# A change to a kernel

A Trainium2 kernel in raw Bass. Each change is traced through the code before it is run; then its result is given, and at the end why.

## The inputs

From the reference program:

~~~python
kernel_name = 'mk_perceiver_d1_seqx_r8_4dff60'
~~~

The reference program's inputs, by name, type and shape:

~~~text
x: float32 [64, 64, 128]
ctx_1024: float32 [64, 128, 128]
L0_xattn_Wq: float32 [128, 128]
L0_xattn_bq: float32 [128]
L0_xattn_Wk: float32 [128, 128]
L0_xattn_bk: float32 [128]
L0_xattn_Wv: float32 [128, 128]
L0_xattn_bv: float32 [128]
L0_xattn_Wo: float32 [128, 128]
L0_xattn_bo: float32 [128]
L0_xattn_gamma: float32 [128]
L0_xattn_beta: float32 [128]
L0_attn_Wq: float32 [128, 128]
L0_attn_bq: float32 [128]
L0_attn_Wk: float32 [128, 128]
L0_attn_bk: float32 [128]
L0_attn_Wv: float32 [128, 128]
L0_attn_bv: float32 [128]
L0_attn_Wo: float32 [128, 128]
L0_attn_bo: float32 [128]
L0_ffn_shared_w1: float32 [512, 128]
L0_ffn_shared_w2: float32 [128, 512]
L0_ffn_experts_w1: float32 [8, 512, 128]
L0_ffn_experts_w2: float32 [8, 128, 512]
L0_ffn_gate_w: float32 [8, 128]
~~~

## The kernel

This version passes the check below. Parts that the changes do not touch are left out, as marked.

~~~python
import numpy as np
import concourse.bass as bass
from concourse import mybir
from contextlib import ExitStack
F32 = mybir.dt.float32
F16 = mybir.dt.float16
BF16 = mybir.dt.bfloat16
U32 = mybir.dt.uint32
I32 = mybir.dt.int32
ALU = mybir.AluOpType
ACT = mybir.ActivationFunctionType
AX = mybir.AxisListType
B, S, SK, D = 64, 64, 128, 128
HEADS = 16
HD = D // HEADS
P = 128
EPS = 1e-5
E, HID = 8, 512
XSCALE = float(HD) ** -0.5
ASCALE = float(D) ** -0.5
MASKED = -1e30
CONSTS = 53
NT = B * S // P
HALVES = 16
PAIRS = 2
CB = 4
UNITS = 8
VW = 2 * HD + 1
# ... lines 29 to 35 stand in the diff
GT = 4
FG = NT // GT
AHEAD = 3
EARLY = 2
BEFORE = 6
# ... lines 41 to 44 left out
T = B * S
# ... lines 46 to 53 left out
ROWS = ["xbq", "xbk", "xbv", "xbo", "abq", "abk", "abv", "abo", "gamma", "beta"]
MATS = ["xWq", "xWk", "xWv", "xWo", "aWq", "aWk", "aWv", "aWo"]
# ... lines 56 to 77 left out
SLOT_OF = {n: s for n, s, _, _ in MISC}
# ... lines 79 to 82 left out
        return isinstance(h, int) and h in PART_AT
    return valid(h)
def need(eng, sem, value):
    if not isinstance(value, int) or value > 0:
        eng.wait_ge(sem, value)
def perceiver(nc, x, ctx, mats, rows, sw1, sw2, ew1, ew2, gate_w, out):
    es = ExitStack()
    with es:
        def sb(name, shape, dt=F32):
            return es.enter_context(nc.sbuf_tensor(name, shape, dt))
        def sem(name):
            return es.enter_context(nc.semaphore(name))
# ... lines 95 to 97 left out
        x_all = sb("x_all", [P, NT, D])
        x2T = sb("x2T", [P, HL, NT * P], F16)
        rows_of = sb("rows_of", [P, NT, 2, ROW])
        ident = sb("ident", [P, P])
        neg_ident = sb("neg_ident", [P, P], BF16)
        busy = sb("busy", [P, 512], BF16)
# ... lines 104 to 107 left out
        row_in = sb("row_in", [len(ROWS), D])
        vec = sb("vec", [P, len(ROWS) + E])
        bcast = sb("bcast", [P, 4, D])
        gate_in = sb("gate_in", [E, D])
# ... lines 112 to 115 left out
        before = sb("before", [P, P], F16)
# ... lines 117 to 138 left out
        either = sb("either", [P, NT, E], F16)
# ... lines 140 to 162 left out
        WT = asb("WT", [P, len(MATS), D])
        ctx_in = asb("ctx_in", [P, 2, CB, D])
        xn = asb("xn", [P, 2, D])
        xnT_sb = asb("xnT_sb", [P, 2 * P])
        cT = [asb(f"cT{r}", [P, CB * SK]) for r in range(2)]
        q_parts = asb("q_parts", [P, HL, CB * S], F16)
        k_parts = asb("k_parts", [P, HL, CB * SK], F16)
        Qs = [asb(f"Qs{r}", [P, HEADS, CB, S], F16) for r in range(2)]
        Ks = [asb(f"Ks{r}", [P, HEADS, SK], F16) for r in range(2)]
# ... lines 172 to 175 left out
        mat_in = p32[:, :, :].rearrange("p a (m d) -> p (a m) d", d=D)
# ... lines 177 to 201 left out
        h_hi = [sb(f"h_hi{r}", [P, U_N], F16) for r in range(RING)]
        h_lo = [sb(f"h_lo{r}", [P, U_N], F16) for r in range(RING)]
        row_info = [sb(f"row_info{r}", [P, BT, 2]) for r in range(LB)]
        xT = [sb(f"xT{r}", [P, HL, BR], F16) for r in range(LB)]
        y_sb = [sb(f"y_sb{r}", [P, BT, D]) for r in range(RING)]
# ... lines 207 to 219 stand in the diff
        U_ps = bank[0:4]
        Y_ps = bank[4:6]
        R_ps = X_ps[0]
        x_mats_in, a_mats_in = sem("x_mats_in"), sem("a_mats_in")
        rows_in, x_in, ctx_loaded = sem("rows_in"), sem("x_in"), sem("ctx_loaded")
        w_loaded = [sem(f"w_loaded{r}") for r in range(4)]
        gate_loaded, gate_split = sem("gate_loaded"), sem("gate_split")
        consts_pool = sem("consts_pool")
        setup_pe, setup_ev, setup_dve = sem("setup_pe"), sem("setup_ev"), sem("setup_dve")
        mm = {n: sem(f"mm_{n}") for n in SLOT_OF}
        ev = {n: sem(f"ev_{n}") for n in SLOT_OF}
        m_done, max_done = sem("m_done"), sem("max_done")
        t_done, exp_done = sem("t_done"), sem("exp_done")
        v_done, norm_done, norm_step = sem("v_done"), sem("norm_done"), sem("norm_step")
        p_hi_done, p_lo_dve, p_lo_pool = sem("p_hi_done"), sem("p_lo_dve"), sem("p_lo_pool")
        q_hi_ready, k_hi_ready, v_hi_ready = sem("q_hi_ready"), sem("k_hi_ready"), sem("v_hi_ready")
        q_written, k_written, stacked = sem("q_written"), sem("k_written"), sem("stacked")
        zeroed = sem("zeroed")
        LN = ["x", "y", "x1", "x2"]
        stat = {n: sem(f"stat_{n}") for n in LN}
        vpe_done = {n: sem(f"vpe_{n}") for n in LN}
        rstd_done = {n: sem(f"rstd_{n}") for n in LN}
        normed = {n: sem(f"normed_{n}") for n in LN}
        xb_done, yg_done, x1_done, x1b_done = sem("xb_done"), sem("yg_done"), sem("x1_done"), sem("x1b_done")
        x2_done = ev["z"]
        sm_max, nbias_done, p2_done, rrs_done = sem("sm_max"), sem("nbias_done"), sem("p2_done"), sem("rrs_done")
        x2_hi_done, x2T_in, rows_copied = sem("x2_hi_done"), sem("x2T_in"), sem("rows_copied")
        wt_pe, wt_hi, wt_lo = sem("wt_pe"), sem("wt_hi"), sem("wt_lo")
        top_done, gate_step, gate_exp = sem("top_done"), sem("gate_step"), sem("gate_exp")
        u_done, silu_done, hhi_done, hlo_done = sem("u_done"), sem("silu_done"), sem("hhi_done"), sem("hlo_done")
        d_done, y_done = sem("d_done"), sem("y_done")
        picked, placed, padded = sem("picked"), sem("placed"), sem("padded")
        table, tables_ready = sem("table"), sem("tables_ready")
        row_step, rows_full, block_seen = sem("row_step"), sem("rows_full"), sem("block_seen")
        listed_done = sem("listed_done")
        loaded = [sem(f"loaded{r}") for r in range(LB)]
        scattered = [sem(f"scattered{r}") for r in range(RING)]
        yt_loaded = [sem(f"yt_loaded{g}") for g in range(FG)]
        yt_summed, odd_summed, routed_added = sem("yt_summed"), sem("odd_summed"), sem("routed_added")
        stored = sem("stored")
        block = es.enter_context(nc.Block())
        x_v = x.rearrange("(t two) s d -> (two s) t d", two=2)
        out_v = out.rearrange("(t two) s d -> (two s) t d", two=2)
        ctx_v = ctx.rearrange("b k d -> k b d")
        def two_tiles(h):
            return slice(2 * h, 2 * h + 2) if isinstance(h, int) else bass.ds(h * 2, 2)
        def one_tile(h, t):
# ... lines 267 to 273 stand in the diff
                step(h, h % 2)
            with eng.Fori(2, LOOPED // 2) as i:
                step(i * 2, 0)
                step(i * 2 + 1, 1)
            for h in range(LOOPED, HALVES + 2):
                step(h, h % 2)
        def beside(h):
            return PART_AT.get(h) if isinstance(h, int) else None
        def weights_at(h, s):
            n = h * UNITS + s - WEIGHTS_FROM if isinstance(h, int) else -1
# ... lines 284 to 294 left out
        def low_part(eng, h, s):
            eng.wait_ge(p_hi_done, UNITS * h + s + 1)
            need(eng, v_done, UNITS * h + s - 3)
            eng.tensor_tensor(p_lo[:, s % 4, :], p32[:, s % 2, :], p_hi[:, s % 4, :],
                              ALU.subtract).then_inc(low_of(h, s)[0], 1)
        def bank_free(eng, name, h):
            at = [n for n, *_ in MISC].index(name)
            own = MISC[at][3]
            for back in list(range(at - 1, -1, -1)) + list(range(len(MISC) - 1, at, -1)):
                n, _, rel, b = MISC[back]
                hh = h + rel - (1 if back > at else 0)
# ... lines 306 to 311 stand in the diff
        def _(sp):
            def load_mats(first, loaded_sem):
                for n in range(first, first + 4):
                    sp.dma_start(mat_in[:, n, :], mats[n]).then_inc(loaded_sem, 16)
            def load_x(h):
                tiles = two_tiles(h)
# ... lines 318 to 342 stand in the diff
                need(sp, ctx_loaded, 16 * h)
                sp.dma_start(ctx_in[:, r, :, :],
                             ctx_v[:, batches, :]).then_inc(ctx_loaded, 16)
            def x2_rows(h):
                sp.wait_ge(rows_full, h + 1)
                need(sp, x2T_in, 32 * h)
                need(sp, rows_copied, 16 * h)
                for t in range(2 * h, 2 * h + 2):
                    sp.dma_start_transpose(x2T[:, :, t * P:t * P + P], rows_of[:, t, 0, 0:D].bitcast(F16)).then_inc(x2T_in, 16)
# ... lines 352 to 360 left out
            def turn(h, r):
                if valid(h + 2):
                    load_x(h + 2)
                if valid(h + 1):
                    load_ctx(h + 1, 1 - r)
                write_parts(h, r)
                if valid(h - 5):
                    x2_rows(h - 5)
# ... lines 369 to 376 stand in the diff
                turn(h, h % 2)
            for n in range(4):
                load_weight(n)
            for h in range(HALVES - 2, HALVES + 3):
# ... lines 381 to 386 left out
            sp.wait_ge(consts_pool, CONSTS)
# ... lines 388 to 396 left out
            def fetch(i):
                for b in range(LB):
# ... lines 399 to 402 left out
                    sp.dma_start_transpose(xT[b][:, :, :], listed[bass.ds(first, BR), 0:D].bitcast(F16)).then_inc(loaded[b], 16)
# ... lines 404 to 413 left out
            for g in range(FG):
# ... lines 415 to 418 left out
                sp.dma_start(out_v[:, tiles, :], x_all[:, tiles, :]).then_inc(stored, 16)
            sp.wait_ge(stored, 16 * FG)
        @block.gpsimd
        def _(pool):
            pool.dma_start(gate_in[:, :], gate_w).then_inc(gate_loaded, 16)
            pool.memset(ident[:, :], 0.0).then_inc(consts_pool, 1)
            pool.memset(causal[:, :], 0.0).then_inc(consts_pool, 1)
            pool.wait_ge(consts_pool, 2)
# ... lines 427 to 433 left out
            pool.memset(minus_half[:, :], -0.5).then_inc(consts_pool, 1)
            pool.memset(eps2[:, :], EPS).then_inc(consts_pool, 1)
            def root(n, h):
                i = LN.index(n)
                pool.wait_ge(stat[n], h * 4 + 4)
                need(pool, normed[n], h * 2)
                pool.tensor_tensor(vpe[:, i, :], mv[:, i, :, 1], eps2[:, :], ALU.add).then_inc(vpe_done[n], 1)
                pool.wait_ge(vpe_done[n], h + 1)
                pool.tensor_tensor(rstd[:, i, :], vpe[:, i, :], minus_half[:, :], ALU.pow).then_inc(rstd_done[n], 1)
            def send(part, m):
# ... lines 444 to 447 left out
                if t == t0:
                    pool.wait_ge(placed, 2 * part + 1 + n)
# ... lines 450 to 454 left out
            def step(h, r):
                for s in range(UNITS):
# ... lines 457 to 461 left out
                    if s == 4 and valid(h - 1):
                        root("y", h - 1)
                        pool.wait_ge(normed["y"], (h - 1) * 2 + 2)
                        pool.tensor_tensor(yg[:, :, :], yn[:, :, :],
                                           bcast[:, 2:3, :].broadcast_to([P, 2, D]), ALU.mult).then_inc(yg_done, 1)
# ... lines 467 to 470 left out
                        pool.tensor_tensor(x1[1 - r][:, :, :], yg[:, :, :], xb[:, :, :], ALU.add).then_inc(x1_done, 1)
                    if s == 5 and valid(h - 1):
                        root("x1", h - 1)
                        pool.wait_ge(x1_done, h)
                        pool.tensor_tensor(x1b[1 - r][:, :, :], x1[1 - r][:, :, :],
                                           bcast[:, 1:2, :].broadcast_to([P, 2, D]), ALU.add).then_inc(x1b_done, 1)
                    if s == 0 and valid(h - 3):
                        root("x2", h - 3)
                    if s == 7 and valid(h):
                        pool.wait_ge(x_in, (h + 1) * 16)
                        need(pool, x1_done, h)
                        pool.tensor_tensor(xb[:, :, :], x_all[:, two_tiles(h), :],
# ... lines 483 to 489 stand in the diff
                for e in range(E):
                    pool.memset(iota8[:, e:e + 1], float(e)).then_inc(consts_pool, 1)
                    pool.memset(region[:, e:e + 1], float(e * REGION)).then_inc(consts_pool, 1)
                    pool.memset(upto[:, e, 0:e + 1], 1.0).then_inc(consts_pool, 1)
                    if e < E - 1:
                        pool.memset(upto[:, e, e + 1:E], 0.0).then_inc(consts_pool, 1)
                pool.memset(ones16[:, :], 1.0).then_inc(consts_pool, 1)
                pool.memset(padding[:, :, :], 0.0).then_inc(consts_pool, 1)
                pool.memset(before[:, :], 1.0).then_inc(consts_pool, 1)
                pool.iota(block_no_i[:, :], pattern=[[1, BLOCKS + 1]], base=0, channel_multiplier=0).then_inc(consts_pool, 1)
                pool.iota(fills_i[:, :], pattern=[[BR, T // BR]], base=0, channel_multiplier=0).then_inc(consts_pool, 1)
                for n in range(2):
                    pool.iota(rows_of[:, :, n, D:D + 1].bitcast(I32), pattern=[[P, NT], [0, 1]], base=n * T,
                              channel_multiplier=1).then_inc(consts_pool, 1)
                pool.wait_ge(consts_pool, CONSTS - 4)
                pool.affine_select(out=before[:, :], in_=before[:, :], compare_op=ALU.is_gt, fill=0.0, base=0,
                                   pattern=[[1, P]], channel_multiplier=-1).then_inc(consts_pool, 1)
# ... lines 507 to 515 stand in the diff
            def scatter(i):
                for b in range(LB):
                    pool.wait_ge(y_done, i * LB + BEFORE + b + 1)
                    need(pool, block_seen, i * LB + b)
                    pool.tensor_tensor(wait_mark[:, :], eps2[:, 0:1], eps2[:, 0:1], ALU.add).then_inc(block_seen, 1)
# ... lines 521 to 526 left out
            with pool.Fori(1, BLOCKS // LB) as i:
                scatter(i)
            for g in range(0, FG, 2):
                pool.wait_ge(yt_loaded[g], 32)
                pool.tensor_tensor(yt[g][:, 0, :, :], yt[g][:, 0, :, :], yt[g][:, 1, :, :],
# ... lines 532 to 551 stand in the diff
            def weights_hi(n):
                act.wait_ge(wt_pe, n + 1)
                dst = (W1_hi, W2_hi)[n % 2]
                act.activation(dst[:, n // 2 * HID:n // 2 * HID + HID], W_ps[n % 4][:, :], ACT.Copy, scale=WSCALE).then_inc(wt_hi, 1)
            def second_weight(part):
                tiles = slice(*PARTS[part])
                act.wait_ge(gate_step, GATE_STEPS * part + 1)
                act.activation(second_exp[:, tiles], gates[:, tiles, 0], ACT.Exp).then_inc(gate_exp, 1)
            def evacuate(name, h, dst, src, func=ACT.Copy, **kw):
                act.wait_ge(mm[name], h + 1)
                act.activation(dst, src, func, **kw).then_inc(ev[name], 1)
            def step(h, r):
                f, a, b, c, d = h + 2, h + 1, h - 1, h - 2, h - 3
                for s in range(UNITS):
# ... lines 566 to 573 left out
                    if valid(h):
                        act.wait_ge(exp_done, u + 1)
                        need(act, v_done, u - 3)
                        act.activation(p_hi[:, s % 4, :], p32[:, s % 2, :], ACT.Copy).then_inc(p_hi_done, 1)
                    if s == 0 and valid(f):
                        need(act, mm["q"], f)
                        evacuate("xnT", f, xnT_sb[:, :], XB["xnT"][:, 0:2 * P])
                    if s == 0 and valid(c):
                        act.wait_ge(mm["qk"], c + 1)
                        need(act, mm["s"], c)
                        act.activation(QT[:, :], XB["qk"][:, 0:2 * P], ACT.Identity, bias=col("abq"))
                        act.activation(KT[:, :], XB["qk"][:, 2 * P:4 * P], ACT.Identity, bias=col("abk")).then_inc(ev["qk"], 1)
                    if s == 1 and valid(c):
                        need(act, mm["z"], c)
# ... lines 588 to 594 stand in the diff
                        need(act, mm["y"], b)
                        evacuate("oT", b, OT[:, :], XB["oT"][:, 0:2 * P])
                    if s == 3 and valid(f):
                        need(act, mm["v"], f - 1)
                        evacuate("ctxT", f, cT[r][:, :], XB["ctxT"][:, :])
                    if s == 3 and valid(c):
                        act.wait_ge(nbias_done, c + 1)
                        need(act, mm["pT"], c)
                        for t in range(2):
                            act.activation(P2[:, t, :], sm[:, t, :], ACT.Exp, bias=nbias[:, t:t + 1], scale=ASCALE,
                                           accum_out=rs[:, t:t + 1]).then_inc(p2_done, 1)
                    if s == 3 and valid(d):
                        act.wait_ge(normed["x2"], 2 * d + 2)
                        act.activation(rows_of[:, two_tiles(d), 0, 0:D // 2].bitcast(F16), x2n[:, :, :], ACT.Copy).then_inc(x2_hi_done, 1)
                    if s == 4 and valid(f):
                        act.wait_ge(mm["k"], f + 1)
                        need(act, k_written, 32 * f)
                        act.activation(k_parts[:, 0, :], XB["k"][:, :], ACT.Identity, bias=col("xbk")).then_inc(k_hi_ready, 1)
# ... lines 613 to 615 left out
                    if s == 5 and valid(a):
                        act.wait_ge(mm["v"], a + 1)
                        need(act, v_done, UNITS * (a - 1))
                        act.activation(V_hi[1 - r][:, :, :, 0:2 * HD].rearrange("p t h w -> p (t h) w"),
                                       XB["v"][:, :].rearrange("p (n w) -> p n w", w=2 * HD), ACT.Copy).then_inc(v_hi_ready, 1)
                    if s == 7 and valid(b):
                        need(act, mm["v2"], b)
                        evacuate("x1T", b, x1T_sb[:, :], XB["x1T"][:, 0:2 * P])
# ... lines 624 to 627 left out
            def unit(n, k):
                act.wait_ge(u_done, n + 1)
                need(act, hlo_done, n - RING + 1)
                act.activation(h32[k % RING][:, :], U_ps[k % RING][:, :], ACT.Silu, scale=1.0 / WSCALE).then_inc(silu_done, 1)
                act.wait_ge(silu_done, n + 1)
                need(act, d_done, n - RING + 1)
                act.activation(h_hi[k % RING][:, :], h32[k % RING][:, :], ACT.Copy).then_inc(hhi_done, 1)
            def routed(i, end):
# ... lines 636 to 642 stand in the diff
            second_weight(LAST)
            for n in range(EARLY * CH, N0):
                unit(n, n)
            routed(0, False)
            with act.Fori(1, BLOCKS // LB - 1) as i:
                routed(i, False)
            routed(BLOCKS // LB - 1, True)
            for n in range(N1, NU):
# ... lines 651 to 664 stand in the diff
                dve.wait_ge(setup_ev, 4)
                dve.wait_ge(setup_pe, 5)
# ... lines 667 to 672 stand in the diff
                dve.memset(scratch[:, 2 * i:2 * i + 1], 0.0)
                for t in range(2):
                    dve.bn_stats(st[:, i, t, :], src[:, t, :]).then_inc(stat[n], 1)
                dve.wait_ge(stat[n], h * 4 + 2)
                dve.memset(scratch[:, 2 * i + 1:2 * i + 2], 0.0)
                for t in range(2):
                    dve.bn_aggr(mv[:, i, t, :], st[:, i, t, :]).then_inc(stat[n], 1)
            def normalise(n, h, src, dst):
                i = LN.index(n)
                dve.wait_ge(rstd_done[n], h + 1)
                dve.wait_ge(stat[n], h * 4 + 4)
                for t in range(2):
                    dve.tensor_scalar(dst[:, t, :], src[:, t, :], mv[:, i, t, 0:1], rstd[:, i, t:t + 1],
                                      ALU.subtract, ALU.mult).then_inc(normed[n], 1)
            def weights_lo(n):
                dve.wait_ge(wt_hi, n + 1)
                part = slice(n // 2 * HID, n // 2 * HID + HID)
                dve.scalar_tensor_tensor((W1_lo, W2_lo)[n % 2][:, part], W_ps[n % 4][:, :], WSCALE, (W1_hi, W2_hi)[n % 2][:, part],
                                         ALU.mult, ALU.subtract).then_inc(wt_lo, 1)
            def route(part, stage):
# ... lines 693 to 697 left out
                if stage == 0:
                    dve.wait_ge(mm["lg"], part + 1)
                    dve.tensor_scalar(lg[:, tiles, :], G_ps[:, t0 * E:t1 * E].rearrange("p (t e) -> p t e", e=E),
                                      1.0 / WSCALE, None, ALU.mult).then_inc(ev["lg"], 1)
                    dve.wait_ge(ev["lg"], part + 1)
                    for t in range(t0, t1):
                        dve.max(top[:, t, :], lg[:, t, :]).then_inc(top_done, 1)
                if stage == 1:
                    dve.wait_ge(top_done, logs + nt)
                    dve.tensor_tensor(gates[:, tiles, 0], top[:, tiles, 1], top[:, tiles, 0], ALU.subtract).then_inc(gate_step, 1)
# ... lines 708 to 711 left out
                if stage == 2:
                    dve.wait_ge(gate_exp, part + 1)
                    dve.tensor_scalar(gates[:, tiles, 1], second_exp[:, tiles], 1.0, None, ALU.add).then_inc(gate_step, 1)
# ... lines 715 to 717 left out
                    dve.tensor_tensor(gates[:, tiles, 1], gates[:, tiles, 0], second_exp[:, tiles], ALU.mult).then_inc(gate_step, 1)
# ... lines 719 to 748 left out
            def normalise_tile(h, p):
# ... lines 750 to 755 left out
                for o in range(2):
                    rows_ = slice(S * o, S * o + S)
# ... lines 758 to 760 left out
            def step(h, r):
                f, a, b, c, d = h + 2, h + 1, h - 1, h - 2, h - 3
                for s in range(UNITS):
                    hm, u = (h, UNITS * h + s + 2)
                    if s >= UNITS - 2:
                        hm = h + 1
# ... lines 767 to 852 left out
            def unit(n, k):
                dve.wait_ge(hhi_done, n + 1)
                need(dve, d_done, n - RING + 1)
                dve.tensor_tensor(h_lo[k % RING][:, :], h32[k % RING][:, :], h_hi[k % RING][:, :],
                                  ALU.subtract).then_inc(hlo_done, 1)
# ... lines 858 to 864 left out
            def shared_out(g):
                dve.wait_ge(d_done, (g + 1) * CH if g < BEFORE else N1 + (g - BEFORE + 1) * CH)
                tiles = x_all[:, g * GT:g * GT + GT, :]
                dve.scalar_tensor_tensor(tiles, Y_ps[g % 2][:, :].rearrange("p (t d) -> p t d", d=D), 1.0 / WSCALE, tiles,
                                         ALU.mult, ALU.add).then_inc(y_done, 1)
            def routed_in(g):
# ... lines 871 to 873 left out
                else:
                    dve.wait_ge(yt_loaded[g], 32)
                    dve.tensor_tensor(buf[:, 0, :, :], buf[:, 0, :, :], buf[:, 1, :, :], ALU.add).then_inc(odd_summed, 1)
# ... lines 877 to 879 left out
                dve.tensor_tensor(tiles, tiles, buf[:, 0, :, :], ALU.add).then_inc(routed_added, 1)
# ... lines 881 to 887 left out
                            else:
                                block_out(i if b else i - 1, (b - 1) % LB)
            def shared_before(first, end):
                for n in range(first, end):
# ... lines 892 to 898 stand in the diff
                route(LAST, stage)
            dve.wait_ge(table, 1)
            dve.tensor_tensor(fill[:, :, :], load[:, :].unsqueeze(2).broadcast_to([1, E, T // BR]),
                              fills[:, :].unsqueeze(1).broadcast_to([1, E, T // BR]), ALU.is_gt).then_inc(table, 1)
            dve.tensor_tensor(pad0[:, :], load[:, :], region[0:1, :], ALU.add).then_inc(tables_ready, 1)
            dve.wait_ge(table, 2)
            dve.tensor_reduce(nblocks[:, :], fill[:, :, :], AX.X, ALU.add).then_inc(table, 1)
            dve.wait_ge(table, 3)
            dve.tensor_tensor(blocks_upto[:, :, :], nblocks[:, :].unsqueeze(1).broadcast_to([1, E, E]), upto[:, :, :],
                              ALU.mult).then_inc(table, 1)
            dve.wait_ge(table, 4)
            dve.tensor_reduce(last_block[:, :], blocks_upto[:, :, :], AX.X, ALU.add).then_inc(table, 1)
            dve.wait_ge(table, 5)
            dve.tensor_tensor(passed[:, :, :], block_no[:, :].unsqueeze(2).broadcast_to([1, BLOCKS + 1, E]),
                              last_block[:, :].unsqueeze(1).broadcast_to([1, BLOCKS + 1, E]), ALU.is_ge).then_inc(table, 1)
            dve.wait_ge(table, 6)
            dve.tensor_reduce(block_expert[:, :], passed[:, :, :], AX.X, ALU.add).then_inc(table, 1)
            dve.tensor_tensor(blocks_passed[:, :, :], passed[:, :, :], nblocks[:, :].unsqueeze(1).broadcast_to([1, BLOCKS + 1, E]),
                              ALU.mult).then_inc(table, 1)
            dve.wait_ge(table, 8)
            dve.tensor_reduce(expert_first[:, :], blocks_passed[:, :, :], AX.X, ALU.add).then_inc(table, 1)
            dve.tensor_scalar(w_col[:, :], block_expert[:, :], float(HID), None, ALU.mult).then_inc(tables_ready, 1)
            dve.wait_ge(table, 9)
            dve.tensor_tensor(block_row[:, :], block_no[:, :], expert_first[:, :], ALU.subtract).then_inc(table, 1)
            dve.wait_ge(table, 10)
            dve.tensor_scalar(expert_first[:, :], block_expert[:, :], float(REGION), None, ALU.mult).then_inc(table, 1)
            dve.wait_ge(table, 11)
            dve.scalar_tensor_tensor(block_row[:, :], block_row[:, :], float(BR), expert_first[:, :], ALU.mult,
                                     ALU.add).then_inc(table, 1)
# ... lines 928 to 940 left out
                    shared_out(BEFORE + (n - N1) // CH - 1)
                for g in adds.get(n, ()):
                    routed_in(g)
            shared_out(FG - 1)
# ... lines 945 to 964 stand in the diff
                pe.wait_ge(setup_ev, 2)
                for n, name in enumerate(("xbo", "abo", "gamma", "beta")):
                    r = ROWS.index(name)
                    last = pe.matmul(T_ps[1][:, n * D:n * D + D], ident[0:nv, r:r + 1].broadcast_to([nv, P]), row_in[:, :],
                                     start=True, stop=True)
                last.then_inc(setup_pe, 1)
                pe.wait_ge(setup_ev, 3)
                for n, (bv, wo) in enumerate((("xbv", "xWo"), ("abv", "aWo"))):
                    c = ROWS.index(bv)
                    last = pe.matmul(PV_ps[0][:, n * D:n * D + D], vec[:, c:c + 1].broadcast_to([P, P]),
# ... lines 975 to 980 stand in the diff
                return WT[:, MATS.index(name), :]
            def shared_bank(name, h, ring):
                x = XB[name]
                if name == "xnT":
                    pe.wait_ge(normed["x"], 2 * h + 2)
                    for t in range(2):
                        last = pe.transpose(x[:, t * P:t * P + P], xn[:, t, :], ident[:, :])
                if name == "ctxT":
                    pe.wait_ge(ctx_loaded, 16 * h + 16)
                    for b in range(CB):
                        last = pe.transpose(x[:, b * P:b * P + P], ctx_in[:, ring, b, :], ident[:, :])
                if name == "q":
                    pe.wait_ge(ev["xnT"], h + 1)
                    last = pe.matmul(x[:, 0:2 * P], W("xWq"), xnT_sb[:, :], start=True, stop=True)
                if name == "k":
                    pe.wait_ge(ev["ctxT"], h + 1)
# ... lines 997 to 1007 left out
                if name == "y":
                    pe.wait_ge(ev["oT"], h + 1)
# ... lines 1010 to 1015 left out
                if name == "qk":
                    pe.wait_ge(ev["x1T"], h + 1)
# ... lines 1018 to 1022 left out
                if name == "s":
                    pe.wait_ge(ev["qk"], h + 1)
# ... lines 1025 to 1037 left out
            def logits(part):
# ... lines 1039 to 1042 left out
                last.then_inc(mm["lg"], 1)
            def ranks(part):
                t0, t1 = PARTS[part]
                pe.wait_ge(picked, 2 * part + 2)
# ... lines 1047 to 1059 left out
                last.then_inc(mm["rank"], 1)
# ... lines 1061 to 1069 left out
            def step(h, r):
                for s in range(UNITS):
                    u = UNITS * h + s
                    if valid(h):
# ... lines 1074 to 1078 left out
                        for n in range(2 * PAIR):
                            pe.matmul(T_ps[s % 2][:, n * P:n * P + P],
                                      m_bf[:, r * UNITS + s, n:n + 1].broadcast_to([P, P]), neg_ident[:, :],
                                      start=(n == 0), stop=False)
                        for n in range(PAIR):
                            hd = PAIR * s + n
                            last = pe.matmul(T_ps[s % 2][:, n * CB * S:n * CB * S + CB * S], Ks[r][:, hd, :],
                                             Qs[r][:, hd, :, :].rearrange("p b q -> p (b q)"),
                                             start=False, stop=(n == PAIR - 1))
                        last.then_inc(t_done, 1)
                    hm, unit_m = (h, s + 2) if s < UNITS - 2 else (h + 1, s + 2 - UNITS)
# ... lines 1090 to 1096 stand in the diff
                            for p in range(PAIRS):
                                last = pe.matmul(M_ps[s % 2][:, (PAIRS * n + p) * P:(PAIRS * n + p) * P + P],
                                                 Qs[rm][:, hd, 2 * p:2 * p + 2, :].rearrange("p b q -> p (b q)"),
                                                 Ks[rm][:, hd, :], start=True, stop=True)
                        last.then_inc(m_done, 1)
                    for back in VALUES_AT[s]:
# ... lines 1103 to 1107 left out
                        if sv == 0:
                            pe.wait_ge(ev["v"], hv + 1)
# ... lines 1110 to 1171 left out
            def routed(i, end):
                for m in range(LB * BU):
# ... lines 1174 to 1178 left out
                    else:
                        routed_up(i, b, q, col[i * LB + b])
                    routed_down(i, m // BU, m % BU, col[i * LB + m // BU])
            def shared_before(first, end):
                for n in range(first, end):
# ... lines 1184 to 1186 left out
                    else:
                        if m == 0:
                            pe.wait_ge(tables_ready, 2)
                        if m % BU == 0:
                            col[m // BU] = weights_of(m // BU)
# ... lines 1192 to 1198 stand in the diff
                shared_up(n)
            shared_before(0, EARLY * CH)
            step(HALVES + 2, 0)
            pe.wait_ge(x2T_in, 32 * HALVES)
            for name in ("x1T", "z"):
                pe.wait_ge(ev[name], HALVES)
# ... lines 1205 to 1234 left out
~~~

## The check

Each version is built for the chip and then run in the instruction-level simulator with its race detector on. The run must end, and the outputs must be finite and agree with the reference within bounds. A version can fail by a data race, a semaphore race, a deadlock, NaN or inf, wrong values, a read of memory that it has not written, or a refusal by the build. The simulator fills memory that was never written with NaN and refuses most reads of bytes that still belong to an earlier tile. The race detector takes semaphore waits and drains, with what follows from them, as order. Queue order serves between TensorE's matmuls and transposes, except in the row-tile case below; on another engine it does not order a compute instruction's write after an earlier compute instruction's read, whatever the distance. It also counts as data races, when nothing orders them, two engines on one PSUM bank and 32-partition quadrant, reads included; two matmuls from different row tiles of one tiling mode into one bank and quadrant; and two Pool instructions in which different Q7 cores both read or both write the same 16 partitions, the cores being counted from each operand's start partition. A wait on an engine's compute instruction covers its earlier compute instructions. Most reads of SBUF or PSUM bytes last written under another tensor's name are refused, padding included.

## Change 1, to the kernel above

~~~diff
--- before.py
+++ after.py
@@ -29,7 +29,7 @@
 NE = E + 1
 CH = HID // P
 RING = 4
-FIRST = -3
+FIRST = -1
 HL = 2
 ROWS_B = 2 * HL * HD
 PAIR = HEADS // UNITS
@@ -207,13 +207,14 @@
         yt = [sb(f"yt{g}", [P, 2, GT, D]) for g in range(FG)]
         listed = nc.dram_tensor("listed", (E * REGION + BR, ROW), F32).ap()
         results = nc.dram_tensor("results", (2 * T, D), F32).ap()
-        q_rows = nc.dram_tensor("q_rows", (2, P, HL, CB * S), F16).ap()
-        k_rows = nc.dram_tensor("k_rows", (2, HL, P, HL, CB * SK), F16).ap()
+        q_rows = nc.dram_tensor("q_rows", (2, HEADS, HL, HD, HL, CB * S), F16).ap()
+        k_rows = nc.dram_tensor("k_rows", (2, HEADS, HL, HD, HL, CB * SK), F16).ap()
         bank = [es.enter_context(nc.psum_tensor(f"bank{n}", [P, 512], F32)) for n in range(8)]
         T_ps = bank[0:2]
         M_ps = bank[2:4]
         PV_ps = bank[4:6]
         X_ps = bank[6:8]
+        CTX0, K0 = bank[5], bank[3]
         XB = {n: X_ps[b] for n, _, _, b in MISC}
         W_ps = bank[2:6]
         G_ps = X_ps[0]
@@ -267,7 +268,8 @@
             return slice(2 * h + t, 2 * h + t + 1) if isinstance(h, int) else bass.ds(h * 2 + t, 1)
         def half_cols(h):
             return slice(2 * P * h, 2 * P * (h + 1)) if isinstance(h, int) else bass.ds(h * (2 * P), 2 * P)
-        def most_steps(eng, step, setup):
+        def most_steps(eng, step, prologue, setup):
+            prologue()
             for h in range(FIRST, 4):
                 if h == 0:
                     setup()
@@ -306,6 +308,14 @@
                 if b == own and runs(n, hh):
                     eng.wait_ge(ev[n], PART_AT[hh] + 1 if n in ONCE else (hh + 1) * (2 if n == "z" else 1))
                     return
+        def stack_keys(eng, r):
+            k_from = k_rows[r].rearrange("h x i a (b k) -> b (x i a) h k", b=CB)
+            for b in range(CB):
+                eng.dma_start(Ks[r][ROWS_B * b:ROWS_B * (b + 1), :, :], k_from[b]).then_inc(stacked, 16)
+        def stack_queries(eng, r):
+            q_from = q_rows[r].rearrange("h x i a (b q) -> b (x i a) h q", b=CB)
+            for b in range(CB):
+                eng.dma_start(Qs[r][ROWS_B * b:ROWS_B * (b + 1), :, b, :], q_from[b]).then_inc(stacked, 16)
         def one(n):
             return slice(n, n + 1) if isinstance(n, int) else bass.ds(n, 1)
         @block.sync
@@ -318,25 +328,24 @@
                 need(sp, x_in, 16 * h)
                 sp.dma_start(x_all[:, tiles, :], x_v[:, tiles, :]).then_inc(x_in, 16)
             def write_parts(h, r):
+                sp.wait_ge(ev["k"], h + 1)
+                for copy in range(HL):
+                    sp.dma_start(k_rows[r, :, copy].rearrange("h i a c -> h i (a c)"),
+                                 k_parts[:, :, :].rearrange("p a c -> p (a c)")).then_inc(k_written, 16)
                 sp.wait_ge(ev["q"], h + 1)
-                sp.dma_start(q_rows[r], q_parts[:, :, :]).then_inc(q_written, 16)
-                sp.wait_ge(ev["k"], h + 1)
+                sp.dma_start(q_rows[r, :, 0].rearrange("h i a c -> h i (a c)"),
+                             q_parts[:, :, :].rearrange("p a c -> p (a c)")).then_inc(q_written, 16)
                 for part in range(HL):
-                    sp.dma_start(k_rows[r, part],
-                                 k_parts[:, part:part + 1, :].broadcast_to([P, HL, CB * SK])).then_inc(k_written, 16)
+                    sp.dma_start(q_rows[r, :, 1, :, part], q_parts[:, 1 - part, :]).then_inc(q_written, 16)
             def stack(h, r):
-                sp.wait_ge(q_written, 16 * h + 16)
                 sp.wait_ge(k_written, 32 * h + 32)
                 need(sp, t_done, UNITS * (h - 1))
-                if not isinstance(h, int) or h < 2:
-                    sp.wait_ge(zeroed, 2)
-                q_from = q_rows[r].rearrange("(h i) l (b q) -> b (i l) h q", i=HD, b=CB)
-                k_from = k_rows[r].rearrange("a (h i) l (b k) -> a b (i l) h k", i=HD, b=CB)
-                for b in range(CB):
-                    for a in range(HL):
-                        rows_ = slice(ROWS_B * b + HL * HD * a, ROWS_B * b + HL * HD * a + HL * HD)
-                        sp.dma_start(Qs[r][rows_, :, b, :], q_from[b]).then_inc(stacked, 16)
-                        sp.dma_start(Ks[r][rows_, :, :], k_from[a, b]).then_inc(stacked, 16)
+                stack_keys(sp, r)
+                if h > 0:
+                    if h < 2:
+                        sp.wait_ge(zeroed, h + 1)
+                    sp.wait_ge(q_written, 48 * h + 48)
+                    stack_queries(sp, r)
             def load_ctx(h, r):
                 batches = slice(CB * h, CB * h + CB) if isinstance(h, int) else bass.ds(h * CB, CB)
                 need(sp, mm["ctxT"], h - 1)
@@ -369,8 +378,6 @@
                 stack(h, r)
             load_x(0)
             load_mats(0, x_mats_in)
-            load_ctx(0, 0)
-            sp.wait_ge(rows_in, 16 * len(ROWS))
             load_mats(4, a_mats_in)
             load_x(1)
             for h in range(HALVES):
@@ -483,7 +490,9 @@
                                            bcast[:, 3:4, :].broadcast_to([P, 2, D]), ALU.add).then_inc(xb_done, 1)
                     for m in range(SENT[h][s] if isinstance(h, int) and h in SENT else 0):
                         send_next()
-            def setup():
+            def prologue():
+                root("x", 0)
+                root("x", 1)
                 for r in range(2):
                     pool.memset(V_hi[r][:, :, :, 2 * HD:VW], 1.0).then_inc(consts_pool, 1)
                     pool.memset(V_lo[r][:, :, :, 2 * HD:VW], 0.0).then_inc(consts_pool, 1)
@@ -507,9 +516,10 @@
                 pool.memset(padding[:, :, D:D + 1].bitcast(I32), NOWHERE).then_inc(consts_pool, 1)
                 pool.tensor_copy(block_no[:, :], block_no_i[:, :]).then_inc(consts_pool, 1)
                 pool.tensor_copy(fills[:, :], fills_i[:, :]).then_inc(consts_pool, 1)
+            def setup():
                 pool.wait_ge(setup_dve, 2)
             pool.wait_ge(consts_pool, 7)
-            most_steps(pool, step, setup)
+            most_steps(pool, step, prologue, setup)
             step(HALVES + 2, 0)
             for _ in range(2 * NT - sum(map(sum, SENT.values()))):
                 send_next()
@@ -532,20 +542,32 @@
                                    ALU.add).then_inc(yt_summed, 1)
         @block.scalar
         def _(act):
+            act.dma_start(ctx_in[:, 0, :, :], ctx_v[:, 0:CB, :]).then_inc(ctx_loaded, 16)
             for n, v in enumerate(rows):
                 act.dma_start(row_in[n:n + 1, :], v.rearrange("(a n) -> a n", a=1)).then_inc(rows_in, 16)
             act.wait_ge(consts_pool, 7)
             act.activation(exp_mark[:, :], eps2[:, 0:1], ACT.Exp)
-            act.wait_ge(setup_pe, 1)
-            act.activation(WT[:, 0:4, :], T_ps[0][:, :], ACT.Copy).then_inc(setup_ev, 1)
-            act.wait_ge(setup_pe, 2)
-            act.activation(vec[:, :], T_ps[1][:, 0:len(ROWS) + E], ACT.Copy).then_inc(setup_ev, 1)
-            act.wait_ge(setup_ev, 2)
-            def setup():
+            def prologue():
+                evacuate("ctxT", 0, cT[0][:, :], CTX0[:, :])
+                act.wait_ge(setup_pe, 1)
+                act.activation(WT[:, 0:4, :], T_ps[0][:, :], ACT.Copy).then_inc(setup_ev, 1)
+                act.wait_ge(setup_pe, 2)
+                act.activation(vec[:, :], T_ps[1][:, 0:len(ROWS) + E], ACT.Copy).then_inc(setup_ev, 1)
+                evacuate("xnT", 0, xnT_sb[:, :], XB["xnT"][:, 0:2 * P])
+                act.wait_ge(setup_ev, 2)
+                act.wait_ge(mm["k"], 1)
+                act.activation(k_parts[:, 0, :], K0[:, :], ACT.Identity, bias=col("xbk")).then_inc(k_hi_ready, 1)
+                act.wait_ge(mm["q"], 1)
+                act.activation(q_parts[:, 0, :], XB["q"][:, 0:2 * P], ACT.Identity, bias=col("xbq")).then_inc(q_hi_ready, 1)
                 act.wait_ge(setup_pe, 3)
                 act.activation(WT[:, 4:8, :], T_ps[0][:, :], ACT.Copy).then_inc(setup_ev, 1)
                 act.wait_ge(setup_pe, 4)
                 act.activation(bcast[:, :, :], T_ps[1][:, :], ACT.Copy).then_inc(setup_ev, 1)
+                act.wait_ge(zeroed, 1)
+                act.wait_ge(q_written, 48)
+                stack_queries(act, 0)
+            def setup():
+                pass
             def col(name):
                 n = ROWS.index(name)
                 return vec[:, n:n + 1]
@@ -588,7 +610,7 @@
                         evacuate("v2", c, V2[:, :, :], XB["v2"][:, 0:2 * P])
                     if s == 2 and valid(f):
                         act.wait_ge(mm["q"], f + 1)
-                        need(act, q_written, 16 * f)
+                        need(act, q_written, 48 * f)
                         act.activation(q_parts[:, 0, :], XB["q"][:, 0:2 * P], ACT.Identity,
                                        bias=col("xbq")).then_inc(q_hi_ready, 1)
                     if s == 2 and valid(b):
@@ -636,7 +658,7 @@
                 for b in range(LB):
                     for q in range(BU):
                         unit(i * (LB * BU) + N0 + b * BU + q, b * BU + q)
-            most_steps(act, step, setup)
+            most_steps(act, step, prologue, setup)
             for n in range(EARLY * CH):
                 unit(n, n)
             step(HALVES + 2, 0)
@@ -651,14 +673,26 @@
                 unit(n, n)
         @block.vector
         def _(dve):
-            for r in range(2):
-                dve.memset(Qs[r][:, :, :, :], 0.0).then_inc(zeroed, 1)
-            dve.wait_ge(consts_pool, 4)
-            dve.memset(busy[:, :], 0.0).then_inc(zeroed, 1)
-            dve.tensor_scalar(neg_ident[:, :], ident[:, :], -1.0, None, ALU.mult).then_inc(setup_dve, 1)
-            def setup():
-                dve.wait_ge(consts_pool, CONSTS)
+            dve.memset(Qs[0][:, :, :, :], 0.0).then_inc(zeroed, 1)
+            def prologue():
+                dve.wait_ge(x_in, 16)
+                statistics("x", 0, x_all[:, two_tiles(0), :])
+                dve.wait_ge(consts_pool, 4)
+                dve.tensor_scalar(neg_ident[:, :], ident[:, :], -1.0, None, ALU.mult).then_inc(setup_dve, 1)
+                normalise("x", 0, x_all[:, two_tiles(0), :], xn)
+                dve.memset(Qs[1][:, :, :, :], 0.0).then_inc(zeroed, 1)
+                dve.memset(busy[:, :], 0.0).then_inc(zeroed, 1)
                 dve.wait_ge(setup_ev, 2)
+                dve.wait_ge(k_hi_ready, 1)
+                dve.scalar_tensor_tensor(k_parts[:, 1, :], K0[:, :], vec[:, 1:2], k_parts[:, 0, :],
+                                         ALU.add, ALU.subtract).then_inc(ev["k"], 1)
+                dve.wait_ge(q_hi_ready, 1)
+                dve.scalar_tensor_tensor(q_parts[:, 1, :], XB["q"][:, 0:2 * P], vec[:, 0:1], q_parts[:, 0, :],
+                                         ALU.add, ALU.subtract).then_inc(ev["q"], 1)
+                dve.wait_ge(x_in, 32)
+                statistics("x", 1, x_all[:, two_tiles(1), :])
+                dve.wait_ge(mm["xnT"], 1)
+                normalise("x", 1, x_all[:, two_tiles(1), :], xn)
                 dve.tensor_scalar(gate_hi[:, :], gateT, WSCALE, None, ALU.mult).then_inc(gate_split, 1)
                 dve.wait_ge(gate_split, 1)
                 dve.scalar_tensor_tensor(gate_lo[:, :], gateT, WSCALE, gate_hi[:, :], ALU.mult, ALU.subtract).then_inc(gate_split, 1)
@@ -667,6 +701,8 @@
                 dve.tensor_tensor(bcast[:, 0:2, :], bcast[:, 0:2, :],
                                   PV_ps[0][:, 0:2 * D].rearrange("p (n d) -> p n d", d=D), ALU.add).then_inc(setup_dve, 1)
                 dve.tensor_copy(WT[:, MATS.index("aWv"), :], PV_ps[0][:, 2 * D:3 * D]).then_inc(setup_dve, 1)
+            def setup():
+                dve.wait_ge(consts_pool, CONSTS)
             def statistics(n, h, src):
                 i = LN.index(n)
                 need(dve, normed[n], h * 2)
@@ -892,7 +928,7 @@
                     unit(n, n)
                     if n % CH == 1 and n > 1:
                         shared_out(n // CH - 1)
-            most_steps(dve, step, setup)
+            most_steps(dve, step, prologue, setup)
             shared_before(0, EARLY * CH)
             step(HALVES + 2, 0)
             for stage in range(6):
@@ -945,20 +981,27 @@
             routed_in(FG - 1)
         @block.tensor
         def _(pe):
-            pe.wait_ge(consts_pool, 4)
-            pe.wait_ge(x_mats_in, 16 * 4)
-            for m in range(4):
-                last = pe.transpose(T_ps[0][:, m * P:m * P + P], mat_in[:, m, :], ident[:, :])
-            last.then_inc(setup_pe, 1)
-            pe.wait_ge(rows_in, 16 * len(ROWS))
-            pe.wait_ge(gate_loaded, 16)
             nv = len(ROWS)
-            pe.transpose(T_ps[1][:, 0:nv], row_in[:, :], ident[0:nv, 0:nv])
-            pe.transpose(T_ps[1][:, nv:nv + E], gate_in[:, :], ident[0:E, 0:E]).then_inc(setup_pe, 1)
-            def setup():
-                pe.wait_ge(consts_pool, CONSTS)
+            def prologue():
+                pe.wait_ge(consts_pool, 4)
+                pe.wait_ge(ctx_loaded, 16)
+                for b in range(CB):
+                    last = pe.transpose(CTX0[:, b * P:b * P + P], ctx_in[:, 0, b, :], ident[:, :])
+                last.then_inc(mm["ctxT"], 1)
+                pe.wait_ge(x_mats_in, 16 * 4)
+                for m in range(4):
+                    last = pe.transpose(T_ps[0][:, m * P:m * P + P], mat_in[:, m, :], ident[:, :])
+                last.then_inc(setup_pe, 1)
+                pe.wait_ge(rows_in, 16 * len(ROWS))
+                pe.wait_ge(gate_loaded, 16)
+                pe.transpose(T_ps[1][:, 0:nv], row_in[:, :], ident[0:nv, 0:nv])
+                pe.transpose(T_ps[1][:, nv:nv + E], gate_in[:, :], ident[0:E, 0:E]).then_inc(setup_pe, 1)
+                shared_bank("xnT", 0, 0)
+                pe.wait_ge(ev["ctxT"], 1)
+                pe.wait_ge(setup_ev, 1)
+                pe.matmul(K0[:, :], W("xWk"), cT[0][:, :], start=True, stop=True).then_inc(mm["k"], 1)
+                shared_bank("q", 0, 0)
                 pe.wait_ge(a_mats_in, 16 * 4)
-                pe.wait_ge(setup_ev, 1)
                 for m in range(4):
                     last = pe.transpose(T_ps[0][:, m * P:m * P + P], mat_in[:, 4 + m, :], ident[:, :])
                 last.then_inc(setup_pe, 1)
@@ -975,6 +1018,9 @@
                                      WT[:, MATS.index(wo), :], start=True, stop=True)
                 last = pe.matmul(PV_ps[0][:, 2 * D:3 * D], mat_in[:, MATS.index("aWv"), :], W("aWo"), start=True, stop=True)
                 last.then_inc(setup_pe, 1)
+                pe.wait_ge(ev["q"], 1)
+            def setup():
+                pe.wait_ge(consts_pool, CONSTS)
                 pe.wait_ge(setup_ev, 4)
                 pe.wait_ge(setup_dve, 3)
             def W(name):
@@ -1090,7 +1136,7 @@
                     if valid(hm):
                         rm = r if unit_m == s + 2 else 1 - r
                         if unit_m == 0:
-                            pe.wait_ge(stacked, 16 * 2 * HL * CB * (hm + 1))
+                            pe.wait_ge(stacked, 16 * 2 * CB * (hm + 1))
                         need(pe, max_done, u + 1)
                         for n in range(PAIR):
                             hd = PAIR * unit_m + n
@@ -1192,7 +1238,7 @@
                         routed_up(0, m // BU, m % BU, col[m // BU])
                     shared_down(n)
             col = {}
-            most_steps(pe, step, setup)
+            most_steps(pe, step, prologue, setup)
             pe.wait_ge(exp_done, UNITS * HALVES)
             pe.wait_ge(wt_lo, 2 * NE)
             for n in range(AHEAD):
~~~

### Trace

1. Hunks in order.
 - `FIRST` goes from -3 to -1.
 - `q_rows` and `k_rows` get layout (2, HEADS, HL, HD, HL, columns). `CTX0` is bank 5 and `K0` is bank 3.
 - `most_steps` calls `prologue()` first.
 - New `stack_keys` and `stack_queries`, four DMAs each, all on `stacked`.
 - SP: `write_parts` does keys first, then three query DMAs (`q_written` +48). `stack` issues keys, and queries only for h > 0. `load_ctx(0, 0)` and the `rows_in` wait go.
 - Pool: `root("x", 0)`, `root("x", 1)` and the constants move to the prologue.
 - ACT: loads context 0, does half 0's evacuations and issues half 0's queries.
 - `need(act, q_written, 48 * f)`.
 - DVE: half 0's statistics, k and q low parts, then half 1's statistics and normalise. The `Qs[1]` and `busy` memsets come later.
 - PE: half 0's ctxT, xnT, k and q, with the setup matmuls. The `stacked` wait becomes `16 * 2 * CB * (hm + 1)`.

2. Layout. HEADS=16, HD=8, HL=2, ROWS_B=32, CB=4. `k_rows[r]` as "b (x i a) h k" gives 2*8*2 = 32 rows. The strides of x, i, a nest, so they merge, and the destination is `[32, 16, 128]`. Key row (x,i,a) holds k part a. The query row holds part a for x=0 and, through `q_parts[:, 1 - part, :]`, part 1-a for x=1. The row sum is q_a k_a + q_(1-a) k_a, all four products. Values close. The writes pair a `(16, 8, n)` destination with a `[128, n]` source. Element counts agree (16*8=128) and the order is the same; whether the builder wants equal ranks is not shown, and the Trainium skill does not say.

3. Is there a cycle in the prologue?
 - DVE waits `x_in` 16, then gives `stat["x"]` 4. Pool has passed `consts_pool` 7 and gives rstd 0. DVE normalises into `xn`, so `normed["x"]` = 2.
 - PE transposes context into bank 5; ACT evacuates. PE does the matrices (`setup_pe` 1), rows (2) and xnT. ACT gives `setup_ev` 1, 2 and `ev["xnT"]`. PE then does k and q.
 - ACT writes both high parts, DVE both low parts. Pool's second `root` needs `stat["x"]` 8, which DVE gives after `x_in` 32 and `normed["x"]` 2. No wait in that chain needs CONSTS.
 - PE needs `setup_ev` 2, then 3, and finally `ev["q"]` 1. All are reached, so no cycle.

4. Banks. `K0` is bank 3, also `M_ps[1]`, written again at step -1, s=7. Its readers are ACT's and DVE's k evacuations. PE ends the prologue with `pe.wait_ge(ev["q"], 1)`; DVE does k before q, and ACT's k read comes before `q_hi_ready`. That wait covers both. Bank 5 was released by `ev["ctxT"]` 1. `T_ps[0]` is rewritten after `setup_ev` 1 and 2, and `T_ps[1]` after 2. Closed.

5. Zeroing. ACT waits `zeroed` 1 before queries 0, and the first increment is `Qs[0]`. SP waits 2 for h=1, and the second is `Qs[1]`. SP's h comes from `range(HALVES)`, so `if h > 0` sees an integer. Halves 2 and up reuse a zeroed buffer behind `t_done`.

6. `q_written`. ACT waits 48 before stacking queries 0. Could half 1's writes help meet it? They need `ev["q"]` 2, behind `q_hi_ready` 2 at ACT's step -1, s=2, after that wait in ACT's own stream. Closed. `k_written`: SP waits 32 itself before half 1's writes. `ctx_loaded`: SP's load of context 1 waits 16 first. Closed.

7. `stacked`, half by half. Each half adds 4*16 for keys and 4*16 for queries, 128, matching `16 * 2 * CB`. PE's wait for half 0 is at step -1, s=6 (`unit_m` = 0, hm = 0), at value 128. Half 0's keys come from SP after `k_written` 32. Half 0's queries are issued by ACT at the end of its prologue.

8. Can half 1's increments arrive before that wait is met? `stack(1, 1)` waits `k_written` 64, then `need(sp, t_done, UNITS * 0)`, which emits nothing, then runs `stack_keys(sp, 1)`. That precedes its waits on `zeroed` 2 and `q_written` 96. So +64 depends only on half 1's keys: `ev["k"]` 2, from ACT's s=4 block of step -1 (f=1) and DVE. ACT reaches that block after issuing queries 0, but issuing a DMA is not completing it, and no ACT line waits on `stacked` before it. PE's slot for k is in the left-out table. ACT consumes k at s=4 and ctxT at s=3, which places it before PE's s=6; the exact row is unseen.

9. Then 64 (keys 0) + 64 (keys 1) = 128 meets PE's wait with none of queries 0 landed, and PE would read `Qs[0]` early. Does another wait stop it? `load_x(3)` waits `x_in`; `load_ctx(2, 0)` waits `mm["ctxT"]` 1 and `ctx_loaded` 32; `write_parts(1)` waits `ev["k"]` and `ev["q"]` 2. None follows completion of queries 0. Before the change all of halves 0 and 1 went out on SP's one queue; now the missing increments are on ACT's queue and the substitutes on SP's. The Trainium skill's DMA page says that DMAs sharing one semaphore can fill each other's count, and that nothing orders different issuers but a completion wait.

10. Middle and last halves. For h=2, SP waits `t_done` 8, step 0's s=7, after PE's wait for half 1 at step 0, s=6. For h=15 the wait is `t_done` 112, likewise after PE's wait for half 14. Only h=1 is open.

11. Remaining places. `cT[1]` is written at step -1 while v of half 0 reads `cT[0]`. `xn` is rewritten after `mm["xnT"]` 1. `xnT_sb` for f=1 is held by `mm["q"]` 1. Pool's and PE's `setup` still wait `setup_dve` 2 and 3 before step 0 uses `bcast` and the folded `aWv`. Nothing further opens.

12. Weighing. Deadlock, layout and bank checks close. What remains is `stacked` at 128, which two sets of increments from two queues can meet, with no order between queries 0 and keys 1. The doubt is PE's unseen k slot. The forecast is a semaphore race at PE's first `stacked` wait, with the unordered read of `Qs[0]` as its consequence.

Verdict before the run: it fails with a semaphore race (chance of passing: 30 in 100).

### Result

The version failed with a semaphore race.

~~~text
SemaphoreRace: SP (I-92) increments semaphore 160:stacked from 128 to 144 and is not ordered after PE (I-7054)'s wait for it >= 128, which can be met by Activation (I-2688) (incremented it to 64), SP (I-78) (incremented it to 80), Activation (I-2689) (incremented it to 96), Activation (I-2690) (incremented it to 112), Activation (I-2691) (incremented it to 128) and also by SP (I-78) (incremented it to 80), Activation (I-2689) (incremented it to 96), Activation (I-2690) (incremented it to 112), Activation (I-2691) (incremented it to 128) and this update: on hardware the wait may pass after either.
~~~

## Trying a fix

Steps 8 and 9 name the fault: SP (I-92), raising `stacked` from 128 to 144, is the first key copy of half 1; I-78 is half 0's last key copy, I-2688 to I-2691 its query copies, and PE (I-7054) waits for all eight.

~~~diff
--- before.py
+++ after.py
@@ -341,4 +341,6 @@
                 sp.wait_ge(k_written, 32 * h + 32)
                 need(sp, t_done, UNITS * (h - 1))
+                if h == 1:
+                    sp.wait_ge(stacked, 16 * 2 * CB)
                 stack_keys(sp, r)
                 if h > 0:
~~~

SP now issues half 1's keys only after all eight increments of half 0, so none can stand in for a query copy. ACT's queries need `zeroed` 1 and `q_written` 48, both supplied without this wait, so no cycle appears. Later halves wait on `t_done`, which follows PE's previous `stacked` wait. The remaining risk is a second fault in the new prologue or left-out lines. Chance of passing: 84 in 100.

The patched version passed the check.

The pass confirms that the added wait closes the race and that no second failure was hidden behind it; this version was not run on a chip. It cures the fault: SP issues keys 1 only once all eight copies of half 0 have landed. It gives up overlap of SP's later work with those copies. A wait on `m_done` 1 at the same place would also order keys 1 after PE's wait; no run tested it.

## Why change 1 failed

The rule is that an increment outside a wait's count that could stand in for a counted one must be ordered after that wait, or after the increments that it counted. The message names the missing first order, the added wait supplies the second, and the Trainium skill's DMA page gives the harm: DMAs in flight on one semaphore fill each other's count. Before the change SP's queue carried every increment of `stacked`, and that version passed; one queue alone is no completion order.

The trace in hindsight. Steps 7 to 9 decided it: 64 from keys 0 plus 64 from queries 0 against a wait of 128, with keys 1 free to arrive first. Step 9 took the full replacement, 64 + 64; a single 16 is enough, since seven copies give 112 and 112 + 16 = 128. Both are the same race.

One clause is false: step 8 says that keys 1 depend only on `ev["k"]` 2. SP runs `write_parts(1, 1)` before `stack(1, 1)`, so it has also waited `ev["q"]` 2, as step 9 lists. That wait does not follow completion of queries 0, so the forecast stands.

Step 8 rested on a left-out table: ACT's use of k at s=4 does not by itself fix PE's row. The result settles that doubt, since keys 1 were found not ordered after PE's wait. The patched version keeps the new layout and passes, which settles step 2's doubt about source and destination ranks. Step 10's recount holds: half 2 waits `t_done` 8 and half 15 waits 112.

To carry over. When part of a group of DMAs moves to another issuing engine but keeps its semaphore, check whether the next group's increments can reach the old total first, above all at the first trip, where `need` with a value of 0 emits no wait.
